# A change to a kernel

A Trainium2 kernel in raw Bass. Each change is traced through the code before it is run; then its result is given, and at the end why.

## The inputs

From the reference program:

~~~python
kernel_name = 'mk_xattn_ffn_d2_seqx_r8_ad4d0c'
~~~

The reference program's inputs, by name, type and shape:

~~~text
x: float32 [2, 512, 128]
ctx_1024: float32 [2, 77, 128]
mask_BxS2_bk0: bool [2, 77]
L0_xattn_Wq: float32 [128, 128]
L0_xattn_Wk: float32 [128, 128]
L0_xattn_Wv: float32 [128, 128]
L0_xattn_Wo: float32 [128, 128]
L0_ffn_W1: float32 [8, 512, 128]
L0_ffn_W2: float32 [8, 128, 512]
L0_ffn_Wr: float32 [8, 128]
L1_xattn_rms_scale: float32 [128]
L1_xattn_q_w: float32 [4, 128, 32]
L1_xattn_kv_w: float32 [2, 1, 128, 32]
L1_xattn_out_w: float32 [4, 32, 128]
L1_ffn_W: float32 [128, 128]
L1_ffn_Wp: float32 [32, 128]
L1_ffn_bp: float32 [32]
L1_ffn_sim: float32 [32, 4]
L1_ffn_temp: float32 [1]
L1_ffn_Wd0: float32 [1, 128]
L1_ffn_Wu0: float32 [128, 1]
L1_ffn_Wd1: float32 [2, 128]
L1_ffn_Wu1: float32 [128, 2]
L1_ffn_Wd2: float32 [4, 128]
L1_ffn_Wu2: float32 [128, 4]
L1_ffn_Wd3: float32 [8, 128]
L1_ffn_Wu3: float32 [128, 8]
~~~

## The kernel

This version passes the check below. Parts that the changes do not touch are left out, as marked.

~~~python
import concourse.bass as bass
from concourse import mybir
from contextlib import ExitStack
P = 128
B, S, D = 2, 512, 128
NT = S // P
TILES = B * NT
KC = 77
KCP = 80
H0, HD0 = 16, 8
GH = 4
G0 = H0 // GH
SETS = H0 // GH
VS = GH * HD0
VM = VS + GH + VS
VW = GH * (VM + HD0)
H1, HD1 = 4, 32
E, F = 8, 512
FC = F // P
E1 = 4
RANKS = [1, 2, 4, 8]
RSUM = sum(RANKS)
PROJ = 32
LAG = 4
NH = 2 * LAG
UE = B * FC
US = 2 * UE
PAIRS = E // 2
NEVER = -(2.0 ** 100)
CLAMP = 4.605170185988091
LAYERS = 4
def columns(*widths):
    out, at = {}, 0
    for name, n in widths:
        out[name] = slice(at, at + n)
        at += n
    return out, at
# ... lines 38 to 43 left out
def fused_layers(nc, x, ctx_nat, ctx_t, mask, c0, w0, c1, w1, moe, out):
# ... lines 45 to 47 left out
    ALU = mybir.AluOpType
    ACT = mybir.ActivationFunctionType
    AX = mybir.AxisListType
    with ExitStack() as ctx:
        def sb(name, shape, dt=fp32):
            return ctx.enter_context(nc.sbuf_tensor(name, shape, dt))
        def sem(name):
            return ctx.enter_context(nc.semaphore(name))
        def sems(name, n=B):
            return [sem(f"{name}{k}") for k in range(n)]
        PS = ctx.enter_context(nc.psum_tensor("PS", [P, 8, 512], fp32))
        C0s = sb("C0s", [P, C0W]); W0s = sb("W0s", [P, W0W])
        C1s = sb("C1s", [P, C1W]); W1s = sb("W1s", [P, W1W])
        ident = C0s[:, C0["ident"]]
        identr = sb("identr", [P, P], f32r)
        X = sb("X", [P, TILES, D])
        Z = sb("Z", [P, TILES, D])
        stats = sb("stats", [P, TILES, 6]); mv = sb("mv", [P, TILES, 2])
        rstd = sb("rstd", [P, TILES]); ve = sb("ve", [P, TILES]); mhalf = sb("mhalf", [P, TILES]); one = sb("one", [P, 1])
        ZT = sb("ZT", [P, B * S])
# ... lines 68 to 70 left out
        negm = sb("negm", [P, B, NT, G0, GH])
        mcat = sb("mcat", [P, B, NT, P], f32r)
        rs = sb("rs", [P, SETS, NT, GH])
        On = sb("On", [P, NT, D])
# ... lines 75 to 77 left out
        PT = shared[0:KC, 2464:5536].rearrange("p (u j n) -> p u j n", u=3, j=2)
        Osb = shared[0:VM, 5536:7584].rearrange("p (s n) -> p s n", s=SETS)
        Vp = sb("Vp", [P, B, SETS, VW], f32r)
        Zhi = sb("Zhi", [P, B * S], f32r); Zlo = sb("Zlo", [P, B * S], f32r)
        Wraw = sb("Wraw", [P, 2, 2, F]); Whi = sb("Whi", [P, 2, 2, F], f32r); Wlo = sb("Wlo", [P, 2, 2, F], f32r)
        Sf = sb("Sf", [P, LAG, S])
        Hhi = Qaug[:, :, :, :].rearrange("p b g n -> p (b g) n")
# ... lines 85 to 118 left out
        stats_ok = sems("stats_ok"); rstd_ok = sems("rstd_ok"); z_ok = sems("z_ok"); zt_ps = sems("zt_ps"); zt_ok = sems("zt_ok"); x_ok = sems("x_ok")
        consts = sem("consts"); idr_ok = sem("idr_ok"); kones = sem("kones"); gsel_ok = sem("gsel_ok")
        k_ps = sem("k_ps"); k_full = sem("k_full"); k_hi = sem("k_hi"); k_ok = sems("k_ok"); v_ps = sem("v_ps"); v_clear = sem("v_clear"); v_hi = sem("v_hi"); v_ok = sem("v_ok")
        q_ps = sem("q_ps"); q_hi = sem("q_hi"); q_ok = sem("q_ok")
        nat_ps = sem("nat_ps"); nat_max = sem("nat_max"); m_cat = sem("m_cat"); m_ps = sem("m_ps"); m_ok = sem("m_ok")
        sc_ps = sem("sc_ps"); exp_ok = sem("exp_ok"); pt_hi = sems("pt_hi"); pt_lo = sems("pt_lo"); pv_ok = sem("pv_ok"); acc_sb = sem("acc_sb")
        on_ps = sem("on_ps"); on_ok = sem("on_ok"); ont_ps = sem("ont_ps"); ont_ok = sem("ont_ok"); proj_ps = sem("proj_ps")
# ... lines 126 to 142 left out
        QBANK = (1, 2, 3, 0)
        QBANK1 = ((3, 2), (5, 4))
        BANKS = ((6, 7, 0, 1), (4, 5, 2, 3))
        def tiles(b):
            return slice(b * NT, (b + 1) * NT)
        def tokens(b):
            return slice(b * S, (b + 1) * S)
        block = ctx.enter_context(nc.Block())
        @block.sync
        def _(sp):
            def part(cols):
                return w0[:, cols]
            sp.dma_start(X[:, tiles(0), :], x_d[:, tiles(0), :]).then_inc(ld_x[0], 16)
            sp.dma_start(W0s[:, W0["q"]], part(W0["q"])).then_inc(ld_wq, 16)
            sp.dma_start(X[:, tiles(1), :], x_d[:, tiles(1), :]).then_inc(ld_x[1], 16)
            sp.dma_start(W0s[:, W0["v"].start:W0["o"].stop], part(slice(W0["v"].start, W0["o"].stop))).then_inc(ld_wvo, 16)
            sp.dma_start(C1s[:, :], c1).then_inc(ld_c1, 16)
            sp.dma_start(W1s[:, :], w1).then_inc(ld_w1, 16)
            sp.dma_start(ctxn[:, :, :], ctx_nat).then_inc(ld_ctxn, 16)
            sp.dma_start(maskw[:, :], mask).then_inc(ld_mask, 16)
            for k in range(2):
                sp.dma_start(Wraw[:, k, :, :], moe[k]).then_inc(ld_moe[k], 16)
            with sp.Fori(1, PAIRS) as i:
                for k in range(2):
                    sp.wait_ge(w_down[k], i)
                    sp.dma_start(Wraw[:, k, :, :], moe[2 * i + k]).then_inc(ld_moe[k], 16)
            for b in range(B):
                sp.wait_ge(x_ok[b], LAYERS)
                sp.dma_start(out_d[:, tiles(b), :], X[:, tiles(b), :]).then_inc(stored, 16)
            sp.wait_ge(stored, 16 * B)
        @block.gpsimd
        def _(pool):
            def link(ins, count=[0]):
                count[0] += 1
                ins.then_inc(pool_step, 1)
                pool.wait_ge(pool_step, count[0])
            def inverse_root(layer, b):
                pool.wait_ge(stats_ok[b], layer + 1)
                nc.gpsimd.tensor_tensor(rstd[:, tiles(b)], ve[:, tiles(b)], mhalf[:, tiles(b)], ALU.pow).then_inc(rstd_ok[b], 1)
                pool.wait_ge(rstd_ok[b], layer + 1)
            def split_weights(i, k, half, ready, n):
                pool.wait_ge(ld_moe[k], 16 * i + 16)
                if ready:
                    pool.wait_ge(*ready)
                hi, lo, raw = Whi[:, k, half, :], Wlo[:, k, half, :], Wraw[:, k, half, :]
                nc.gpsimd.tensor_tensor(hi, raw, one[:, :].broadcast_to([P, F]), ALU.mult).then_inc(w_hi, 1)
                pool.wait_ge(w_hi, 4 * i + n + 1)
                done = (w_up, w_down)[half][k]
                nc.gpsimd.tensor_tensor(lo, raw, hi.bitcast(fp32), ALU.subtract).then_inc(done, 1)
                pool.wait_ge(done, i + 1)
# ... lines 193 to 199 left out
            pool.wait_ge(ld_id, 16)
            nc.gpsimd.tensor_copy(identr[:, :], ident).then_inc(idr_ok, 1)
            pool.wait_ge(idr_ok, 1)
            inverse_root(0, 1)
            nc.gpsimd.memset(mcat[:, :, :, :].bitcast(fp32), 0.0).then_inc(consts, 1)
            pool.wait_ge(consts, 1)
            nc.gpsimd.memset(Hlo[:, :, :].bitcast(fp32), 0.0).then_inc(consts, 1)
            pool.wait_ge(consts, 2)
            nc.gpsimd.memset(more_parts[:, :, :].bitcast(fp32), 0.0).then_inc(consts, 1)
            pool.wait_ge(consts, 3)
            split_weights(0, 0, 0, None, 0)
            split_weights(0, 1, 0, None, 1)
# ... lines 212 to 217 left out
            def probs_low(u):
                pool.wait_ge(pt_hi[0], u + 1)
                nc.gpsimd.tensor_tensor(PTlo[u % 3][0:KC, 0, :], PT[:, u % 3, 0, :], PThi[u % 3][0:KC, 0, :].bitcast(fp32), ALU.subtract).then_inc(pt_lo[0], 1)
                pool.wait_ge(pt_lo[0], u + 1)
# ... lines 222 to 233 left out
            def gate_picker(i, k, ready):
                if ready:
                    pool.wait_ge(*ready)
                nc.gpsimd.tensor_tensor(gsel[:, k, :], C1s[0:2 * E, bass.ds(C1["gsel"].start + (2 * i + k) * P, P)],
                                        one[0:2 * E, :].broadcast_to([2 * E, P]), ALU.mult).then_inc(gsel_ok, 1)
                pool.wait_ge(gsel_ok, 2 * i + k + 1)
# ... lines 240 to 256 left out
            def proj_norms(b):
                pool.wait_ge(pss_ok, b + 1)
                nc.gpsimd.tensor_tensor(rn[:, b, :], ss[:, b, :], mhalf[:, 0:NT], ALU.pow).then_inc(prn_ok, 1)
                pool.wait_ge(prn_ok, b + 1)
# ... lines 261 to 265 left out
        def _(act):
# ... lines 267 to 270 left out
            def copy(to, source):
                return nc.scalar.activation(to, source, ACT.Copy)
            def zt_copy(layer, b, bank):
                act.wait_ge(zt_ps[b], layer + 1)
                copy(ZT[:, tokens(b)], PS[:, bank, :]).then_inc(zt_ok[b], 1)
            def q_high(b, g):
                act.wait_ge(q_ps, G0 * b + g + 1)
                copy(Qaug[0:96, b, g, :], PS[0:96, QBANK[g], :]).then_inc(q_hi, 1)
            def k_high(b):
                act.wait_ge(k_full, b + 1)
                copy(Kaug[0:96, b, :, :], Kf[:, b, :, :, :].rearrange("p g i k -> p g (i k)")).then_inc(k_hi, 1)
            def m_rows(b):
                act.wait_ge(m_ps, b + 1)
                for g in range(G0):
                    copy(Qaug[96:P, b, g, :], PS[32 * g:32 * g + 32, 4, :]).then_inc(m_ok, 1)
# ... lines 286 to 298 left out
            def acc_copy(b, s):
                act.wait_ge(pv_ok, 8 * b + 2 * (s + 1))
                if b:
                    act.wait_ge(on_ps, s + 1)
                copy(Osb[:, s, :], PS[0:VM, 6 + s % 2, :]).then_inc(acc_sb, 1)
            def out_copy(b, bank):
                act.wait_ge(ont_ps, b + 1)
                copy(OnT[:, :], PS[:, bank, :]).then_inc(ont_ok, 1)
            def z_split(b, bank):
                act.wait_ge(zt_ps[b], 2)
                copy(ZT[:, tokens(b)], PS[:, bank, :]).then_inc(zt_ok[b], 1)
                copy(Zhi[:, tokens(b)], PS[:, bank, :]).then_inc(z_hi, 1)
# ... lines 311 to 325 left out
            m_rows(0)
            act.wait_ge(consts, 3)
            for hp in range(8):
                exps(0, hp)
# ... lines 330 to 359 left out
            def half_tanh(b):
                act.wait_ge(margin, b + 1)
                nc.scalar.activation(gw[:, b, 0, :], gw[:, b, 0, :], ACT.Tanh, scale=0.5).then_inc(gw_ok, 1)
            def gate_rows(b):
                act.wait_ge(gt_ps, b + 1)
                copy(gT[:, tokens(b)], PS[0:2 * E, 7 - b, :]).then_inc(gt_ok, 1)
            def gate_copy(i, b):
                act.wait_ge(gate_ps, 4 * i + 2 * b + 1)
                act.wait_ge(y_used, 4 * i + 2 * b + 1)
                copy(Gs[:, 0, :], PS[:, 6, :]).then_inc(gate_sb[0], 1)
            for j in range(LAG):
                if j == 2:
                    half_tanh(0)
                    out_copy(1, 7)
                hidden(0, j, True)
            for j in range(US):
                hidden(j + LAG >= US, (j + LAG) % US, j + LAG < US)
# ... lines 377 to 397 left out
            def q1_high(b):
                act.wait_ge(q1_rot, b + 1)
                copy(Q1hi[:, tokens(b)], Qr[:, b, 0:S]).then_inc(q1_hi, 1)
            def exp1(b, t):
                act.wait_ge(sub1_ok[b], t + 1)
                nc.scalar.activation(Pn1[:, b, t, :], Pn1[:, b, t, :], ACT.Exp, scale=float(HD1) ** -0.5).then_inc(exp1_ok[b], 1)
            def turned_copy(b, t):
                act.wait_ge(tr1_ps[b], t + 1)
                if t >= 2:
                    act.wait_ge(pv1_ok[b], t - 1)
                copy(PT1[:, b, t % 2, :], PS[0:KC, BANKS[b][0], :]).then_inc(pt1_ok[b], 1)
            def out1_copy(b):
                act.wait_ge(ont1_ps, b + 1)
                copy(OnT1[:, b, :], PS[:, BANKS[b][3], :]).then_inc(ont1_ok, 1)
            def low_rank_exp(b):
                act.wait_ge(d_ok, b + 1)
                nc.scalar.activation(ex[:, b, :, :], ex[:, b, :, :], ACT.Exp).then_inc(ex_ok, 1)
            def gated_down_copy(b):
                act.wait_ge(gd_ps, b + 1)
                copy(gdT[:, b, :], PS[0:RSUM, BANKS[b][2], :]).then_inc(gdt_ok, 1)
# ... lines 418 to 446 left out
        def _(dve):
            def link(ins, count=[0]):
                count[0] += 1
                ins.then_inc(dve_step, 1)
                dve.wait_ge(dve_step, count[0])
# ... lines 452 to 462 left out
            def norm_apply(layer, b):
                dve.wait_ge(rstd_ok[b], layer + 1)
                for t in range(b * NT, (b + 1) * NT):
                    last = nc.vector.tensor_scalar(Z[:, t, :], X[:, t, :], mv[:, t, 0:1], rstd[:, t:t + 1],
                                                   ALU.subtract, ALU.mult)
                last.then_inc(z_ok[b], 1)
            def add_to_x(b, bank):
                nc.vector.tensor_tensor(X[:, tiles(b), :], PS[:, bank, :].rearrange("p (t d) -> p t d", d=D),
                                        X[:, tiles(b), :], ALU.add).then_inc(x_ok[b], 1)
            def k_block(b, g):
                dve.wait_ge(k_ps, g // 2 + 1)
                src = PS[0:96, 6 + g // 2, (g % 2) * B * KC + b * KC:(g % 2) * B * KC + (b + 1) * KC]
                ins = nc.vector.tensor_tensor(Kf[:, b, g, :, :], src.unsqueeze(1).broadcast_to([96, GH, KC]),
                                              C0s[0:96, C0["block"]].rearrange("p (i k) -> p i k", i=GH), ALU.mult)
                if g == G0 - 1:
                    ins.then_inc(k_full, 1)
            def k_low():
                dve.wait_ge(k_hi, 1)
                lo = Kaug[64:96, 0, :, :]
                nc.vector.tensor_tensor(lo, Kf[64:96, 0, :, :, :].rearrange("p g i k -> p g (i k)"), lo.bitcast(fp32), ALU.subtract).then_inc(k_ok[0], 1)
            def q_low(b, g):
                dve.wait_ge(q_hi, G0 * b + g + 1)
                lo = Qaug[32:64, b, g, :]
                nc.vector.tensor_tensor(lo, PS[32:64, QBANK[g], :], lo.bitcast(fp32), ALU.subtract).then_inc(q_ok, 1)
            def nat(b, n):
                u = 8 * b + n
                t, gp = n // 2, n % 2
                bank = (4, 6)[n % 2] if b == 0 else 4
                dve.wait_ge(nat_ps, u + 1)
                nc.vector.tensor_reduce(negm[:, b, t, 2 * gp:2 * gp + 2, :],
                                        PS[:, bank:bank + 2, 0:GH * KC].rearrange("p g (i k) -> p g i k", i=GH),
                                        AX.X, ALU.max, negate=True).then_inc(nat_max, 1)
            def max_parts(b):
                dve.wait_ge(nat_max, 8 * (b + 1))
                dve.wait_ge(consts, 1)
                parts = mcat[:, b, :, :].rearrange("p t (g c) -> p t g c", g=G0)
                for part in (0, 1):
                    for t in range(NT):
# ... lines 501 to 520 left out
            def v_low():
                dve.wait_ge(v_hi, B)
                for b in range(B):
                    heads = Vp[0:KC, b, :, :].rearrange("p s (i c) -> p s i c", i=GH)
                    nc.vector.tensor_tensor(heads[:, :, :, VS + GH:VS + GH + HD0], PS[0:KC, 5, b * D:(b + 1) * D].rearrange("p (s i c) -> p s i c", s=SETS, c=HD0),
                                            heads[:, :, :, 0:HD0].bitcast(fp32), ALU.subtract).then_inc(v_ok, 1)
            def probs_parts(u):
                if u == 0:
                    dve.wait_ge(consts, 3)
                dve.wait_ge(exp_ok, u + 1)
                if u >= 3:
# ... lines 532 to 536 left out
            def z_low(b, bank):
                dve.wait_ge(z_hi, b + 1)
                dve.wait_ge(zt_ok[b], 2)
                nc.vector.tensor_tensor(Zlo[:, tokens(b)], PS[:, bank, :], Zhi[:, tokens(b)].bitcast(fp32),
                                        ALU.subtract).then_inc(zsplit_ok, 1)
            def context_norms():
                dve.wait_ge(ld_ctxn, 16)
                link(nc.vector.tensor_tensor(mn[:, :, :], ctxn[:, :, :], ctxn[:, :, :], ALU.mult))
                link(nc.vector.reduce_sum(cstat[:, :], mn[:, :, :], AX.X))
                nc.vector.tensor_scalar(cstat[:, :], cstat[:, :], 1.0 / D, 1e-6, ALU.mult, ALU.add).then_inc(c_ss, 1)
# ... lines 547 to 556 left out
            def mask_rows():
                dve.wait_ge(ld_mask, 16)
                link(nc.vector.tensor_copy(keep[:, :, :], maskw[:, :].bitcast(u8).rearrange("p (b k) -> p b k", b=B)[:, :, 0:KC]))
                link(nc.vector.memset(onesf[:, :], 1.0))
                link(nc.vector.tensor_copy(onesr[:, :], onesf[:, :]))
                nc.vector.tensor_scalar(fill[:, :, :].rearrange("p b (i k) -> p b i k", i=H1), keep[:, :, :].unsqueeze(2).broadcast_to([1, B, H1, KC]),
                                        -1.0, -NEVER, ALU.add, ALU.mult).then_inc(fill_ok, 1)
            def context_rows():
                dve.wait_ge(c_rms, 1)
                for b in range(B):
                    last = nc.vector.tensor_scalar(mn[:, b, :], ctxn[:, b, :], crms[:, b:b + 1], None, ALU.mult)
                last.then_inc(mn_ok, 1)
# ... lines 569 to 576 left out
            def key_blocks():
                dve.wait_ge(kv1_read, 1)
                link(nc.vector.tensor_tensor(Kr[:, 0, :, :], Kr[:, 0, :, :], Kr[:, 1, :, :], ALU.add))
                link(nc.vector.tensor_tensor(Kb[:, :, :, :], Kr[:, 0, :, :].unsqueeze(2).broadcast_to([P, B, H1, KC]),
                                             C1s[:, C1["block"]].rearrange("p (i k) -> p i k", i=H1).unsqueeze(1).broadcast_to([P, B, H1, KC]), ALU.mult))
            def key_parts():
                whole = Kb[:, :, :, :].rearrange("p b i k -> p b (i k)")
                link(nc.vector.tensor_copy(Kbhi[:, :, :], whole))
                nc.vector.tensor_tensor(Kblo[:, :, :], whole, Kbhi[:, :, :].bitcast(fp32), ALU.subtract).then_inc(k1_ok, 1)
            def directions():
                dve.wait_ge(sim_rn, 1)
                dve.wait_ge(t_exp, 1)
                link(nc.vector.tensor_scalar(sims[:, :], sims[:, :], tscale[:, :], None, ALU.mult))
                link(nc.vector.tensor_tensor(simn[:, :, :], W1s[:, W1["sim"]].rearrange("p (e n) -> p e n", e=E1),
                                             sims[:, :].unsqueeze(2).broadcast_to([P, E1, PROJ]), ALU.mult))
# ... lines 592 to 644 left out
            def logits_copy(b, bank):
                dve.wait_ge(lg_ps, b + 1)
                nc.vector.tensor_copy(Lg[:, tiles(b), :], PS[:, bank, 0:NT * E].rearrange("p (t e) -> p t e", e=E)).then_inc(lg_read, 1)
                dve.wait_ge(lg_read, b + 1)
            def choose(b, n):
                def bc(ap):
                    return ap.unsqueeze(2).broadcast_to([P, NT, E])
# ... lines 652 to 657 left out
                link(nc.vector.tensor_tensor(tied, row, bc(top[:, b, n, :]), ALU.is_equal))
                link(nc.vector.tensor_tensor(tied, tied, C1s[:, C1["tie8"]].unsqueeze(1).broadcast_to([P, NT, E]), ALU.mult))
                link(nc.vector.tensor_reduce(tiem[:, tiles(b)], tied, AX.X, ALU.max))
                link(nc.vector.tensor_tensor(pick[:, b, n, :, :], tied, bc(tiem[:, tiles(b)]), ALU.is_equal))
            def weigh(b):
                def bc(ap):
                    return ap.unsqueeze(2).broadcast_to([P, NT, E])
                dve.wait_ge(gw_ok, b + 1)
                nc.vector.tensor_scalar(gw[:, b, 1, :], gw[:, b, 0, :], -0.5, 0.5, ALU.mult, ALU.add)
                link(nc.vector.tensor_scalar(gw[:, b, 0, :], gw[:, b, 0, :], 0.5, 0.5, ALU.mult, ALU.add))
                g = gate[:, tiles(b), :]
                nc.vector.tensor_tensor(g, pick[:, b, 0, :, :], bc(gw[:, b, 0, :]), ALU.mult)
                link(nc.vector.tensor_tensor(tie[:, tiles(b), :], pick[:, b, 1, :, :], bc(gw[:, b, 1, :]), ALU.mult))
                link(nc.vector.tensor_tensor(g, g, tie[:, tiles(b), :], ALU.add))
                link(nc.vector.tensor_copy(gcat[:, tiles(b), 0:E], g))
                nc.vector.tensor_tensor(gcat[:, tiles(b), E:2 * E], g, gcat[:, tiles(b), 0:E].bitcast(fp32), ALU.subtract).then_inc(gcat_ok, 1)
            def hidden_low(i, j):
                dve.wait_ge(h_hi, US * i + j + 1)
                nc.vector.tensor_tensor(Hlo[:, j % NH, :], Sf[:, j % LAG, :], Hhi[:, j % NH, :].bitcast(fp32), ALU.subtract).then_inc(h_ok, 1)
            def gated(i, n):
                b, k = n // 2, n % 2
                if k == 0:
                    dve.wait_ge(gate_sb[0], 2 * i + b + 1)
                else:
                    dve.wait_ge(gate_ps, 4 * i + n + 1)
                    nc.vector.tensor_copy(Gs[:, 1, :], PS[:, 7, :]).then_inc(gate_sb[1], 1)
                    dve.wait_ge(gate_sb[1], 2 * i + b + 1)
                dve.wait_ge(down_ok, US * i + FC * (n + 1))
                nc.vector.tensor_tensor(Yg[:, :], PS[:, 4 + k, :], Gs[:, k, :], ALU.mult).then_inc(y_used, 1)
                dve.wait_ge(y_used, 4 * i + n + 3)
                acc = Yacc[:, tokens(b)]
                nc.vector.tensor_tensor(acc, acc, Yg[:, :], ALU.add).then_inc(y_added, 1)
                dve.wait_ge(y_added, 4 * i + n + 1)
            normalise(1, 0, 4)
            logits_copy(0, 4)
            choose(0, 0)
            normalise(1, 1, 6)
            choose(0, 1)
            hidden_low(0, 0)
            hidden_low(0, 1)
            weigh(0)
            hidden_low(0, 2)
            dve.wait_ge(proj_ps, 2)
            add_to_x(1, 6)
            norm_stats(1, 1)
            hidden_low(0, 3)
            for j in range(US):
                hidden_low(j + LAG >= US, (j + LAG) % US)
                if j == 0:
                    norm_apply(1, 1)
                if j == 3:
                    gated(0, 0)
                    z_low(1, 0)
                    logits_copy(1, 3)
                if j == 5:
                    choose(1, 0)
                if j == 6:
                    choose(1, 1)
                if j == 7:
                    gated(0, 1)
                if j == 10:
                    weigh(1)
                if j == 14:
                    gated(0, 2)
                if j == 15:
                    gated(0, 3)
                    directions()
            with dve.Fori(1, PAIRS - 1) as i:
                for j in range(US):
                    hidden_low(i + (j + LAG) // US, (j + LAG) % US)
                    if j % FC == FC - 1:
                        gated(i, j // FC)
            for j in range(US):
                if j + LAG < US:
                    hidden_low(PAIRS - 1, j + LAG)
                if j % FC == FC - 1:
                    gated(PAIRS - 1, j // FC)
                if j == 9:
                    dve.wait_ge(y_ps, 1)
                    add_to_x(0, BANKS[0][1])
                    norm_stats(2, 0)
                if j == 10:
                    norm_apply(2, 0)
            def rotate(b):
                for n, table in enumerate(("qcos", "qsin")):
                    dve.wait_ge(q1_ps, 2 * b + n + 1)
                    last = nc.vector.tensor_tensor(Qr[:, b, n * S:(n + 1) * S], PS[:, QBANK1[b][n], :], C1s[:, C1[table]], ALU.mult)
                link(last)
                nc.vector.tensor_tensor(Qr[:, b, 0:S], Qr[:, b, 0:S], Qr[:, b, S:2 * S], ALU.add).then_inc(q1_rot, 1)
            def q1_low(b):
                dve.wait_ge(q1_hi, b + 1)
                nc.vector.tensor_tensor(Q1lo[:, tokens(b)], Qr[:, b, 0:S], Q1hi[:, tokens(b)].bitcast(fp32), ALU.subtract).then_inc(q1_ok, 1)
            def subtract_max(b, t):
                dve.wait_ge(nat1_ps[b], t + 1)
                got = PS[:, BANKS[b][2 + t % 2], 0:H1 * KC].rearrange("p (i k) -> p i k", i=H1)
                link(nc.vector.tensor_reduce(mx1[:, b, t, :], got, AX.X, ALU.max))
                nc.vector.tensor_tensor(Pn1[:, b, t, :].rearrange("p (i k) -> p i k", i=H1), got,
                                        mx1[:, b, t, :].unsqueeze(2).broadcast_to([P, H1, KC]), ALU.subtract).then_inc(sub1_ok[b], 1)
            def sums(b, t):
                dve.wait_ge(exp1_ok[b], t + 1)
                return nc.vector.reduce_sum(rs1[:, b, t, :], Pn1[:, b, t, :].rearrange("p (i k) -> p i k", i=H1), AX.X)
            def reciprocals(b):
                link(sums(b, NT - 1))
                link(nc.vector.reciprocal(rs1[:, b, :, :], rs1[:, b, :, :]))
            def normalise1(b):
                dve.wait_ge(pv1_ok[b], NT)
                nc.vector.tensor_tensor(On1[:, b, :, :].rearrange("p t (h d) -> p t h d", d=HD1),
                                        PS[:, BANKS[b][1], :].rearrange("p (t h d) -> p t h d", t=NT, h=H1),
                                        rs1[:, b, :, :].unsqueeze(3).broadcast_to([P, NT, H1, HD1]), ALU.mult).then_inc(on1_ok[b], 1)
            def residual1(b):
                dve.wait_ge(proj1_ps, b + 1)
                add_to_x(b, BANKS[b][1])
            def bc4(ap):
                return ap.unsqueeze(2).broadcast_to([P, NT, E1])
            def project(b):
                dve.wait_ge(pd_ps, b + 1)
                got = PS[:, BANKS[b][3], 0:NT * (PROJ + RSUM)].rearrange("p (t c) -> p t c", t=NT)
                link(nc.vector.tensor_tensor(pj[:, b, :, :], got[:, :, 0:PROJ], W1s[:, W1["bp"]].unsqueeze(1).broadcast_to([P, NT, PROJ]), ALU.add))
                link(nc.vector.tensor_tensor(sq[:, b, :, 0, :], pj[:, b, :, :], pj[:, b, :, :], ALU.mult))
                link(nc.vector.reduce_sum(ss[:, b, :], sq[:, b, :, 0, :], AX.X))
                nc.vector.tensor_scalar_max(ss[:, b, :], ss[:, b, :], 1e-24).then_inc(pss_ok, 1)
                nc.vector.tensor_copy(dn[:, b, :, :], got[:, :, PROJ:PROJ + RSUM])
            def match(b):
                link(nc.vector.tensor_tensor(sq[:, b, :, :, :], pj[:, b, :, :].unsqueeze(2).broadcast_to([P, NT, E1, PROJ]),
                                             simn[:, :, :].unsqueeze(1).broadcast_to([P, NT, E1, PROJ]), ALU.mult))
                link(nc.vector.reduce_sum(lg[:, b, :, :], sq[:, b, :, :, :], AX.X))
            def margins(b):
                dve.wait_ge(prn_ok, b + 1)
                link(nc.vector.tensor_tensor(lg[:, b, :, :], lg[:, b, :, :], bc4(rn[:, b, :]), ALU.mult))
                link(nc.vector.reduce_max(mx[:, b, :], lg[:, b, :, :], AX.X))
                nc.vector.tensor_tensor(ex[:, b, :, :], lg[:, b, :, :], bc4(mx[:, b, :]), ALU.subtract).then_inc(d_ok, 1)
            def choose_one(b):
                link(nc.vector.tensor_tensor(eq[:, b, :, :], lg[:, b, :, :], bc4(mx[:, b, :]), ALU.is_equal))
                link(nc.vector.tensor_tensor(eq[:, b, :, :], eq[:, b, :, :], C1s[:, C1["tie4"]].unsqueeze(1).broadcast_to([P, NT, E1]), ALU.mult))
                link(nc.vector.reduce_max(mx[:, b, :], eq[:, b, :, :], AX.X))
                link(nc.vector.tensor_tensor(eq[:, b, :, :], eq[:, b, :, :], bc4(mx[:, b, :]), ALU.is_equal))
                dve.wait_ge(ex_ok, b + 1)
                link(nc.vector.reduce_sum(lw[:, b, :], ex[:, b, :, :], AX.X))
                link(nc.vector.reciprocal(lw[:, b, :], lw[:, b, :]))
                link(nc.vector.tensor_tensor(eq[:, b, :, :], eq[:, b, :, :], bc4(lw[:, b, :]), ALU.mult))
                c = 0
                for e, r in enumerate(RANKS):
                    part = dn[:, b, :, c:c + r]
                    last = nc.vector.tensor_tensor(part, part, eq[:, b, :, e:e + 1].broadcast_to([P, NT, r]), ALU.mult)
                    c += r
                last.then_inc(gd_ok, 1)
            def finish(b):
                dve.wait_ge(f_ps, b + 1)
                add_to_x(b, BANKS[b][1])
            def second_residual():
                dve.wait_ge(y_ps, 2)
                add_to_x(1, BANKS[1][1])
            rotate(0)
            second_residual()
            q1_low(0)
            norm_stats(2, 1)
            norm_apply(2, 1)
            subtract_max(0, 0)
            subtract_max(0, 1)
            sums(0, 0)
            subtract_max(0, 2)
            sums(0, 1)
            subtract_max(0, 3)
            sums(0, 2)
            reciprocals(0)
            rotate(1)
            q1_low(1)
            normalise1(0)
            subtract_max(1, 0)
            sums(1, 0)
            subtract_max(1, 1)
            residual1(0)
            norm_stats(3, 0)
            subtract_max(1, 2)
            sums(1, 1)
            subtract_max(1, 3)
            norm_apply(3, 0)
            sums(1, 2)
            reciprocals(1)
            normalise1(1)
            project(0)
            residual1(1)
            norm_stats(3, 1)
            match(0)
            margins(0)
            norm_apply(3, 1)
            choose_one(0)
            project(1)
            match(1)
            finish(0)
            margins(1)
            choose_one(1)
            finish(1)
        @block.tensor
        def _(pe):
            def transposes(layer, b, bank):
                pe.wait_ge(z_ok[b], layer + 1)
                for t in range(NT):
                    last = nc.tensor.transpose(PS[:, bank, t * P:(t + 1) * P], Z[:, b * NT + t, :], ident)
                last.then_inc(zt_ps[b], 1)
            def q_proj(b, g):
                pe.wait_ge(zt_ok[b], 1)
                if b:
                    pe.wait_ge(q_ok, g + 1)
                nc.tensor.matmul(PS[0:96, QBANK[g], :], W0s[:, W0["q"]][:, 96 * g:96 * g + 96],
                                 ZT[:, tokens(b)], start=True, stop=True).then_inc(q_ps, 1)
            def nat(b, n):
                t, gp = n // 2, n % 2
                if b == 0:
                    bank = (4, 6)[n % 2]
                    if n < 2:
                        pe.wait_ge(q_ok, 2 * n + 2)
                    if n >= 2:
                        pe.wait_ge(nat_max, n - 1)
                else:
                    bank = 4
                    pe.wait_ge(nat_max, 8 + n)
                for g in (2 * gp, 2 * gp + 1):
                    last = nc.tensor.matmul(PS[:, bank + g % 2, 0:GH * KC], Qaug[0:96, b, g, t * P:(t + 1) * P],
                                            Kaug[0:96, b, g, :], start=True, stop=True)
                last.then_inc(nat_ps, 1)
            def max_rows(b):
                pe.wait_ge(m_cat, b + 1)
                pe.wait_ge(idr_ok, 1)
                for t in range(NT):
                    last = nc.tensor.matmul(PS[:, 4, t * P:(t + 1) * P], mcat[:, b, t, :], identr[:, :], start=True, stop=True)
                last.then_inc(m_ps, 1)
            def scores(b, hp):
                u = 8 * b + hp
                if hp % 2 == 0:
                    pe.wait_ge(m_ok, G0 * b + hp // 2 + 1)
                if u >= 2:
                    pe.wait_ge(exp_ok, u - 1)
                for j in range(2):
                    g, i = (2 * hp + j) // GH, (2 * hp + j) % GH
                    last = nc.tensor.matmul(PS[0:KC, 2 * (u % 2) + j, :], Kaug[:, b, g, i * KC:(i + 1) * KC],
                                            Qaug[:, b, g, :], start=True, stop=True)
                last.then_inc(sc_ps, 1)
            def values(b, hp):
                u, s = 8 * b + hp, hp // 2
                pe.wait_ge(pt_lo[0], u + 1)
                pe.wait_ge(pt_lo[1], u + 1)
                if hp % 2 == 0 and SETS * b + s >= 2:
                    pe.wait_ge(acc_sb, SETS * b + s - 1)
                for j in range(2):
                    i = (2 * hp + j) % GH
                    stationary = Vp[:, b, s, VM * i:VM * (i + 1)]
                    nc.tensor.matmul(PS[0:VM, 6 + s % 2, :], stationary, PThi[u % 3][:, j, :], start=(i == 0), stop=False)
                    last = nc.tensor.matmul(PS[0:VM, 6 + s % 2, :], stationary, PTlo[u % 3][:, j, :], start=False, stop=(i == GH - 1))
                last.then_inc(pv_ok, 1)
            def out_turn(b, s, bank):
                pe.wait_ge(acc_sb, SETS * b + s + 1)
                for t in range(NT):
                    at = 72 * t + (VS + GH) * (s % 2)
                    last = nc.tensor.matmul(PS[:, bank, at:at + VS + GH], Osb[:, s, t * P:(t + 1) * P], C0s[0:VM, C0["fold"]], start=True, stop=True)
                last.then_inc(on_ps, 1)
            def out_back(b, bank):
                pe.wait_ge(on_ok, 2 * b + 2)
                for t in range(NT):
                    last = nc.tensor.transpose(PS[:, bank, t * P:(t + 1) * P], On[:, t, :], ident)
                last.then_inc(ont_ps, 1)
            def out_proj(b, bank):
                pe.wait_ge(ont_ok, b + 1)
                for t in range(NT):
                    last = nc.tensor.matmul(PS[:, bank, t * P:(t + 1) * P], OnT[:, t * P:(t + 1) * P], W0s[:, W0["o"]],
                                            start=True, stop=True)
                last.then_inc(proj_ps, 1)
            def router(b, bank):
                pe.wait_ge(zt_ok[b], 2)
                for t in range(NT):
                    last = nc.tensor.matmul(PS[:, bank, t * E:(t + 1) * E], ZT[:, b * S + t * P:b * S + (t + 1) * P], W1s[:, W1["r"]], start=True, stop=True)
                last.then_inc(lg_ps, 1)
            pe.wait_ge(ld_wk, 16)
            pe.wait_ge(ld_ctx, 16)
            for g in range(G0):
                last = nc.tensor.matmul(PS[0:96, 6 + g // 2, (g % 2) * B * KC:(g % 2 + 1) * B * KC],
                                        W0s[:, W0["k"]][:, 96 * g:96 * g + 96], ctxT[:, :], start=True, stop=True)
                if g % 2:
                    last.then_inc(k_ps, 1)
            pe.wait_ge(ld_id, 16)
            transposes(0, 0, 0)
            pe.wait_ge(ld_wq, 16)
            for g in range(G0):
                q_proj(0, g)
            pe.wait_ge(ld_wvo, 16)
            for b in range(B):
                last = nc.tensor.matmul(PS[0:KC, 5, b * D:(b + 1) * D], ctxT[:, b * KC:(b + 1) * KC], W0s[:, W0["v"]],
                                        start=True, stop=True)
            last.then_inc(v_ps, 1)
            transposes(0, 1, 4)
            pe.wait_ge(k_ok[0], 1)
            pe.wait_ge(zt_ok[1], 1)
            pe.wait_ge(v_ok, B)
            for n in range(8):
                if n == 1:
                    pe.wait_ge(k_full, 2)
                nat(0, n)
                if n % 2:
                    q_proj(1, n // 2)
            max_rows(0)
            pe.wait_ge(q_ok, 2 * G0)
            pe.wait_ge(kones, 1)
            pe.wait_ge(k_ok[1], 1)
            for hp in range(8):
                scores(0, hp)
                if hp == 0:
                    pe.wait_ge(m_ok, G0)
                nat(1, hp)
                if hp >= 3:
                    values(0, hp - 3)
            values(0, 5)
            values(0, 6)
            max_rows(1)
            out_turn(0, 0, 5)
            out_turn(0, 1, 5)
            values(0, 7)
            for hp in range(8):
                scores(1, hp)
                if hp >= 3:
                    values(1, hp - 3)
                if hp == 1:
                    pe.wait_ge(on_ok, 1)
                    out_turn(0, 2, 5)
                    out_turn(0, 3, 5)
                if hp == 2:
                    out_back(0, 5)
                if hp == 0:
                    pe.wait_ge(m_ok, 2 * G0)
                    pe.wait_ge(mn_ok, 1)
                    for b in range(B):
                        last = nc.tensor.transpose(PS[:, 4, b * KC:(b + 1) * KC], mn[:, b, :], ident[0:KC, 0:KC])
                    last.then_inc(mn_ps, 1)
                if hp == 1:
                    pe.wait_ge(w1s_ok, 1)
                    pe.wait_ge(mnt_ok, 1)
                    for n, name in enumerate(("k", "krot")):
                        nc.tensor.matmul(PS[:, 4, n * B * KC:(n + 1) * B * KC], W1s[:, W1[name]], mnT[:, :, :].rearrange("p b k -> p (b k)"), start=True, stop=True)
                    at = 2 * B * KC
                    for b in range(B):
                        last = nc.tensor.matmul(PS[0:KC, 4, at + b * HD1:at + (b + 1) * HD1], mnT[:, b, :], W1s[:, W1["v"]], start=True, stop=True)
                    last.then_inc(kv1_ps, 1)
                if hp == 3:
                    pe.wait_ge(kv1_read, 1)
                    out_proj(0, 4)
                if hp == 6:
                    transposes(1, 0, 5)
                if hp == 7:
                    out_turn(1, 0, 4)
            values(1, 5)
            values(1, 6)
            out_turn(1, 1, 4)
            values(1, 7)
            pe.wait_ge(on_ok, 3)
            router(0, 4)
            def gate_rows(b):
                pe.wait_ge(gcat_ok, b + 1)
                for t in range(NT):
                    last = nc.tensor.matmul(PS[0:2 * E, 7 - b, t * P:(t + 1) * P], gcat[:, b * NT + t, :], identr[:, :], start=True, stop=True)
                last.then_inc(gt_ps, 1)
            def gate_spread(i, n):
                b, k = n // 2, n % 2
                if b == 0:
                    pe.wait_ge(gsel_ok, 2 * i + k + 1)
                nc.tensor.matmul(PS[:, 6 + k, :], gsel[:, k, :], gT[:, tokens(b)], start=True, stop=True).then_inc(gate_ps, 1)
            def three(to, half, k, c, right_hi, right_lo, start, stop):
                hi, lo = Whi[:, k, half, c * P:(c + 1) * P], Wlo[:, k, half, c * P:(c + 1) * P]
                nc.tensor.matmul(to, hi, right_hi, start=start, stop=False)
                nc.tensor.matmul(to, lo, right_hi, start=False, stop=False)
                return nc.tensor.matmul(to, hi, right_lo, start=False, stop=stop)
            def up(i, j, first=False):
                b, k, c = j // (2 * FC), j // FC % 2, j % FC
                if b == 0 and c == 0:
                    pe.wait_ge(w_up[k], i + 1)
                if not first:
                    pe.wait_ge(silu_ok, US * i + j - LAG + 1)
                three(PS[:, j % LAG, :], 0, k, c, Zhi[:, tokens(b)], Zlo[:, tokens(b)], True, True).then_inc(h_ps, 1)
            def down(i, j):
                b, k, c = j // (2 * FC), j // FC % 2, j % FC
                if b == 0 and c == 0:
                    pe.wait_ge(w_down[k], i + 1)
                pe.wait_ge(h_ok, US * i + j + 1)
                if c == 0:
                    pe.wait_ge(y_used, 4 * i + j // FC + 1)
                three(PS[:, 4 + k, :], 1, k, c, Hhi[:, j % NH, :], Hlo[:, j % NH, :], c == 0, c == FC - 1).then_inc(down_ok, 1)
            pe.wait_ge(zsplit_ok, 1)
            pe.wait_ge(exp_ok, 16)
            up(0, 0, True)
            out_turn(1, 2, 6)
            out_turn(1, 3, 6)
            up(0, 1, True)
            up(0, 2, True)
            up(0, 3, True)
            out_back(1, 7)
            pe.wait_ge(lg_read, 1)
            down(0, 0)
            out_proj(1, 6)
            for j in range(US):
                if j:
                    down(0, j)
                if j == 7:
                    pe.wait_ge(silu_ok, 2 * FC)
                    router(1, 3)
                    pe.wait_ge(zsplit_ok, 2)
                    for n in range(2 * FC, 2 * FC + LAG):
                        if n % LAG == 3:
                            pe.wait_ge(lg_read, 2)
                        up(0, n)
                elif not LAG <= j < 2 * FC:
                    up(j + LAG >= US, (j + LAG) % US)
                if j == 2:
                    gate_rows(0)
                if j == 4:
                    pe.wait_ge(gt_ok, 1)
                    pe.wait_ge(x_ok[1], 1)
                    gate_spread(0, 0)
                if j == 5:
                    pe.wait_ge(silu_ok, LAG + 1)
                    transposes(1, 1, 0)
                if j == 6:
                    gate_spread(0, 1)
                if j == 13:
                    gate_rows(1)
                if j == 14:
                    pe.wait_ge(gt_ok, 2)
                    gate_spread(0, 2)
                if j == 15:
                    gate_spread(0, 3)
            with pe.Fori(1, PAIRS - 1) as i:
                for j in range(US):
                    down(i, j)
                    up(i + (j + LAG) // US, (j + LAG) % US)
                    if j % FC == 1:
                        gate_spread(i, j // FC)
            def y_back(b, bank):
                pe.wait_ge(y_added, 4 * PAIRS - 2 * (1 - b))
                for t in range(NT):
                    last = nc.tensor.transpose(PS[:, bank, t * P:(t + 1) * P], Yacc[:, b * S + t * P:b * S + (t + 1) * P], ident)
                last.then_inc(y_ps, 1)
            for j in range(US):
                down(PAIRS - 1, j)
                if j + LAG < US:
                    up(PAIRS - 1, j + LAG)
                if j % FC == 1 and j < 13:
                    gate_spread(PAIRS - 1, j // FC)
                if j == 10:
                    y_back(0, BANKS[0][1])
                if j == 13:
                    pe.wait_ge(x_ok[0], 2)
                    gate_spread(PAIRS - 1, 3)
                if j == 14:
                    pe.wait_ge(silu_ok, PAIRS * US - FC + 1)
                    transposes(2, 0, 0)
            def q1_proj(b, n):
                pe.wait_ge(zt_ok[b], 3)
                pe.wait_ge(x_ok[b], 2)
                nc.tensor.matmul(PS[:, QBANK1[b][n], :], W1s[:, W1[("q", "qrot")[n]]], ZT[:, tokens(b)], start=True, stop=True).then_inc(q1_ps, 1)
            def nat1(b, t):
                if t == 0:
                    pe.wait_ge(q1_ok, b + 1)
                    pe.wait_ge(fill_ok, 1)
                    pe.wait_ge(k1_ok, 1)
                    if b:
                        pe.wait_ge(q1_rot, 1)
                if t >= 2:
                    pe.wait_ge(sub1_ok[b], t - 1)
                to = PS[:, BANKS[b][2 + t % 2], 0:H1 * KC]
                at = slice(b * S + t * P, b * S + (t + 1) * P)
                nc.tensor.matmul(to, Q1hi[:, at], Kbhi[:, b, :], start=True, stop=False)
                nc.tensor.matmul(to, Q1hi[:, at], Kblo[:, b, :], start=False, stop=False)
                nc.tensor.matmul(to, Q1lo[:, at], Kbhi[:, b, :], start=False, stop=False)
                nc.tensor.matmul(to, onesr[:, :], fill[:, b, :], start=False, stop=True).then_inc(nat1_ps[b], 1)
            def turn(b, t):
                pe.wait_ge(exp1_ok[b], t + 1)
                if t:
                    pe.wait_ge(pt1_ok[b], t)
                elif b == 0:
                    pe.wait_ge(y_used, 4 * PAIRS + 2)
                for h in range(H1):
                    last = nc.tensor.transpose(PS[0:KC, BANKS[b][0], h * P:(h + 1) * P], Pn1[:, b, t, h * KC:(h + 1) * KC], ident)
                last.then_inc(tr1_ps[b], 1)
            def values1(b, t):
                pe.wait_ge(pt1_ok[b], t + 1)
                for h in range(H1):
                    at = t * P + h * HD1
                    last = nc.tensor.matmul(PS[:, BANKS[b][1], at:at + HD1], PT1[:, b, t % 2, h * P:(h + 1) * P],
                                            V1[:, b, :], start=True, stop=True)
                last.then_inc(pv1_ok[b], 1)
            def out1_back(b):
                pe.wait_ge(on1_ok[b], 1)
                for t in range(NT):
                    last = nc.tensor.transpose(PS[:, BANKS[b][3], t * P:(t + 1) * P], On1[:, b, t, :], ident)
                last.then_inc(ont1_ps, 1)
            def out1_proj(b):
                pe.wait_ge(ont1_ok, b + 1)
                for t in range(NT):
                    last = nc.tensor.matmul(PS[:, BANKS[b][1], t * P:(t + 1) * P], OnT1[:, b, t * P:(t + 1) * P], W1s[:, W1["o"]], start=True, stop=True)
                last.then_inc(proj1_ps, 1)
            def projections(b):
                pe.wait_ge(zt_ok[b], 4)
                w = PROJ + RSUM
                for t in range(NT):
                    last = nc.tensor.matmul(PS[:, BANKS[b][3], t * w:(t + 1) * w], ZT[:, b * S + t * P:b * S + (t + 1) * P], W1s[:, W1["pd"]], start=True, stop=True)
                last.then_inc(pd_ps, 1)
            def gated_down_rows(b):
                pe.wait_ge(gd_ok, b + 1)
                for t in range(NT):
                    last = nc.tensor.transpose(PS[0:RSUM, BANKS[b][2], t * P:(t + 1) * P], dn[:, b, t, :], ident)
                last.then_inc(gd_ps, 1)
            def base_product(b):
                pe.wait_ge(x_ok[b], 3)
                for t in range(NT):
                    nc.tensor.matmul(PS[:, BANKS[b][1], t * P:(t + 1) * P], ZT[:, b * S + t * P:b * S + (t + 1) * P], W1s[:, W1["base"]], start=(t == 0), stop=False)
            def last_product(b):
                pe.wait_ge(gdt_ok, b + 1)
                for t in range(NT):
                    last = nc.tensor.matmul(PS[:, BANKS[b][1], t * P:(t + 1) * P], gdT[:, b, t * P:(t + 1) * P], W1s[0:RSUM, W1["up"]], start=False, stop=(t == NT - 1))
                last.then_inc(f_ps, 1)
            pe.wait_ge(silu_ok, PAIRS * US)
            q1_proj(0, 0)
            q1_proj(0, 1)
            y_back(1, BANKS[1][1])
            nat1(0, 0)
            nat1(0, 1)
            transposes(2, 1, BANKS[1][0])
            nat1(0, 2)
            turn(0, 0)
            nat1(0, 3)
            q1_proj(1, 0)
            turn(0, 1)
            values1(0, 0)
            q1_proj(1, 1)
            turn(0, 2)
            values1(0, 1)
            turn(0, 3)
            values1(0, 2)
            values1(0, 3)
            nat1(1, 0)
            out1_back(0)
            nat1(1, 1)
            out1_proj(0)
            turn(1, 0)
            nat1(1, 2)
            turn(1, 1)
            values1(1, 0)
            nat1(1, 3)
            turn(1, 2)
            values1(1, 1)
            transposes(3, 0, BANKS[0][0])
            turn(1, 3)
            values1(1, 2)
            values1(1, 3)
            out1_back(1)
            projections(0)
            out1_proj(1)
            base_product(0)
            transposes(3, 1, BANKS[1][0])
            gated_down_rows(0)
            projections(1)
            last_product(0)
            base_product(1)
            gated_down_rows(1)
            last_product(1)
def kernel(**inputs):
    import numpy as np
    import concourse.bacc as bacc
    from concourse.bass_utils import run_bass_kernel_spmd as run
    a = {k: np.asarray(v) for k, v in inputs.items()}
    f4 = np.float32
    def pack(cols, width, **parts):
        out = np.zeros((P, width), f4)
        for name, (row, part) in parts.items():
            out[row:row + part.shape[0], cols[name]] = part
        return out
    row = np.arange(P)
    def block_mask(rows, per, heads):
        m = np.zeros((rows, heads, KC), f4)
        m[np.arange(rows), (np.arange(rows) // per) % heads, :] = 1
        return m.reshape(rows, -1)
    ones = np.zeros((32, GH, KC), f4)
    for i in range(GH):
        ones[i, i] = 1
        ones[GH + i, i] = 1
    fold = np.concatenate([np.eye(VS + GH, dtype=f4), np.eye(VS, VS + GH, dtype=f4)])
    c0 = pack(C0, C0W, ident=(0, np.eye(P, dtype=f4)), block=(0, block_mask(96, HD0, GH)),
              ones=(96, ones.reshape(32, -1)), fold=(0, fold))
    half = HD1 // 2
    timescale = np.power(f4(10000.0), f4(2.0 / HD1) * np.arange(half, dtype=f4)).astype(f4)
    def rope(pos):
        rad = pos.astype(f4)[None, :] / timescale[:, None]
        sin, cos = np.sin(rad), np.cos(rad)
        return np.tile(np.concatenate([cos, cos]), (H1, 1)), np.tile(np.concatenate([-sin, sin]), (H1, 1))
    qcos, qsin = rope(np.arange(KC, KC + S))
    kcos, ksin = rope(np.arange(KC))
    gsel = np.zeros((2 * E, E, P), f4)
    for e in range(E):
        gsel[e, e] = 1
        gsel[E + e, e] = 1
    c1 = pack(C1, C1W, qcos=(0, qcos), qsin=(0, qsin), kcos=(0, kcos), ksin=(0, ksin), block=(0, block_mask(P, HD1, H1)),
              gsel=(0, gsel.reshape(2 * E, -1)),
              tie8=(0, np.tile(np.arange(E, 0, -1, dtype=f4), (P, 1))), tie4=(0, np.tile(np.arange(E1, 0, -1, dtype=f4), (P, 1))))
    def thrice(w):
        w = w.T.reshape(D, G0, 1, GH * HD0)
        return np.broadcast_to(w, (D, G0, 3, GH * HD0)).reshape(D, -1)
    w0 = pack(W0, W0W, k=(0, thrice(a["L0_xattn_Wk"])), q=(0, thrice(a["L0_xattn_Wq"])),
              v=(0, a["L0_xattn_Wv"].T), o=(0, a["L0_xattn_Wo"].T))
    qw = a["L1_xattn_q_w"].transpose(1, 0, 2)
    swap = np.r_[half:HD1, 0:half]
    kw = a["L1_xattn_kv_w"][0, 0]
    downs = np.concatenate([a[f"L1_ffn_Wd{i}"] for i in range(E1)], 0).T
    ups = np.concatenate([a[f"L1_ffn_Wu{i}"] for i in range(E1)], 1).T
    w1 = pack(W1, W1W, r=(0, a["L0_ffn_Wr"].T), q=(0, qw.reshape(D, -1)), qrot=(0, qw[:, :, swap].reshape(D, -1)),
              k=(0, np.tile(kw, (1, H1))), krot=(0, np.tile(kw[:, swap], (1, H1))), v=(0, a["L1_xattn_kv_w"][1, 0]),
              o=(0, a["L1_xattn_out_w"].reshape(D, D)), rms=(0, a["L1_xattn_rms_scale"][:, None]),
              pd=(0, np.concatenate([a["L1_ffn_Wp"].T, downs], 1)), base=(0, a["L1_ffn_W"].T), up=(0, ups),
              bp=(0, np.tile(a["L1_ffn_bp"], (P, 1))), sim=(0, np.tile(a["L1_ffn_sim"].T.reshape(1, -1), (P, 1))),
              temp=(0, np.tile(a["L1_ffn_temp"], (P, 1))))
    up = a["L0_ffn_W1"].transpose(0, 2, 1)
    down = a["L0_ffn_W2"].reshape(E, D, FC, P).transpose(0, 3, 2, 1).reshape(E, P, FC * D)
    mask = np.zeros((B, KCP), np.bool_)
    mask[:, :KC] = a["mask_BxS2_bk0"]
    arrays = {
        "x": a["x"], "ctx_nat": a["ctx_1024"].transpose(1, 0, 2), "ctx_t": a["ctx_1024"].transpose(2, 0, 1).reshape(D, B * KC),
        "mask": mask.view(np.uint32).reshape(1, -1),
        "c0": c0, "w0": w0, "c1": c1, "w1": w1, "moe": np.concatenate([up, down], 2),
    }
    arrays = {k: np.ascontiguousarray(v) for k, v in arrays.items()}
    nc = bacc.Bacc("TRN2", target_bir_lowering=False, num_devices=1)
    args = [nc.dram_tensor(n, v.shape, mybir.dt.from_np(v.dtype), kind="ExternalInput").ap() for n, v in arrays.items()]
    args.append(nc.dram_tensor("out", (B, S, D), mybir.dt.float32, kind="ExternalOutput").ap())
    fused_layers(nc, *args)
    return run(nc, [arrays], core_ids=[0]).results[0]["out"]
~~~

## The check

Each version is built for the chip and then run in the instruction-level simulator with its race detector on. The run must end, and the outputs must be finite and agree with the reference within bounds. A version can fail by a data race, a semaphore race, a deadlock, NaN or inf, wrong values, a read of memory that it has not written, or a refusal by the build. The simulator fills memory that was never written with NaN and refuses most reads of bytes that still belong to an earlier tile.

## Change 1, to the kernel above

~~~diff
--- before.py
+++ after.py
@@ -850,6 +850,9 @@
             finish(1)
         @block.tensor
         def _(pe):
+            def keep_clock(n, bank, moving):
+                for _ in range(n):
+                    nc.tensor.matmul(PS[:, bank, :], identr[:, :], moving, start=True, stop=True)
             def transposes(layer, b, bank):
                 pe.wait_ge(z_ok[b], layer + 1)
                 for t in range(NT):
@@ -954,7 +957,10 @@
                 nat(0, n)
                 if n % 2:
                     q_proj(1, n // 2)
+            pe.wait_ge(nat_max, 7)
+            keep_clock(6, 5, mcat[:, 1, :, :])
             max_rows(0)
+            keep_clock(3, 5, mcat[:, 1, :, :])
             pe.wait_ge(q_ok, 2 * G0)
             pe.wait_ge(kones, 1)
             pe.wait_ge(k_ok[1], 1)
@@ -1176,6 +1182,7 @@
             q1_proj(0, 0)
             q1_proj(0, 1)
             y_back(1, BANKS[1][1])
+            keep_clock(16, 1, Whi[:, 0, 0, :])
             nat1(0, 0)
             nat1(0, 1)
             transposes(2, 1, BANKS[1][0])
@@ -1191,31 +1198,43 @@
             turn(0, 3)
             values1(0, 2)
             values1(0, 3)
+            keep_clock(3, 0, Whi[:, 0, 0, :])
             nat1(1, 0)
             out1_back(0)
             nat1(1, 1)
+            keep_clock(2, 0, Whi[:, 0, 0, :])
             out1_proj(0)
             turn(1, 0)
             nat1(1, 2)
+            keep_clock(2, 0, Whi[:, 0, 0, :])
             turn(1, 1)
             values1(1, 0)
             nat1(1, 3)
+            keep_clock(2, 0, Whi[:, 0, 0, :])
             turn(1, 2)
             values1(1, 1)
             transposes(3, 0, BANKS[0][0])
+            keep_clock(2, 0, Whi[:, 0, 0, :])
             turn(1, 3)
             values1(1, 2)
             values1(1, 3)
+            keep_clock(3, 0, Whi[:, 0, 0, :])
             out1_back(1)
             projections(0)
+            keep_clock(2, 0, Whi[:, 0, 0, :])
             out1_proj(1)
             base_product(0)
+            keep_clock(12, 0, Whi[:, 0, 0, :])
             transposes(3, 1, BANKS[1][0])
+            keep_clock(4, 0, Whi[:, 0, 0, :])
             gated_down_rows(0)
+            keep_clock(3, 6, Whi[:, 0, 0, :])
             projections(1)
             last_product(0)
             base_product(1)
+            keep_clock(14, 6, Whi[:, 0, 0, :])
             gated_down_rows(1)
+            keep_clock(4, 6, Whi[:, 0, 0, :])
             last_product(1)
 def kernel(**inputs):
     import numpy as np
~~~

### Trace

1. The hunks.
 - Hunk 1 adds `keep_clock(n, bank, moving)`: n matmuls on `identr`, each writing all 128 partitions and 512 columns of one PSUM bank, with no increment and no wait.
 - Hunk 2 adds `pe.wait_ge(nat_max, 7)`, six matmuls into bank 5 with moving `mcat[:, 1, :, :]` before `max_rows(0)`, and three more after it.
 - Hunk 3 adds sixteen matmuls into bank 1 from `Whi[:, 0, 0, :]` after `y_back(1, BANKS[1][1])`.
 - Hunk 4 adds groups into bank 0 from `values1(0, 3)` up to `gated_down_rows(0)`, and three groups into bank 6 after it. Nothing is removed.

2. Operands. `identr` is [128, 128] f32r, `Whi[:, 0, 0, :]` is [128, 512] f32r, and `mcat[:, 1, :, :]` is [128, 4, 128] f32r, 512 columns per partition. The output is 512 fp32, 2048 bytes, exactly one bank, which the Trainium skill's PSUM page allows for one matmul. TensorE reads SBUF and writes PSUM. The moving pattern of `mcat` has two free dimensions while the output slice has one; the counts agree at 512, and no printed line shows a refusal. That point stays a small uncertainty.

3. Bank 5 at hunk 2: may an engine still read it? `nat(0, n)` uses `bank = (4, 6)[n % 2]`, writing `bank + g % 2`. Thus n = 0, 2, 4, 6 use banks 4 and 5, and n = 1, 3, 5, 7 use 6 and 7. DVE's `nat` increments `nat_max` once per reduce. At 7, reduces 0 to 6 are complete, and n = 6 was the last to read bank 5. The reduce still in flight, n = 7, reads 6 and 7. The V product also lay in bank 5; `pe.wait_ge(v_ok, B)` precedes the loop and `v_low` is its last printed reader. The bank is free at 7.

4. Can the wait hang? PE has issued `nat(0, 7)` already, and DVE's `nat` itself waits only for `nat_ps`, for u = 0 to 6. Inside `nat(0, 7)` PE itself waited for `nat_max` 6. Nothing DVE needs for reduce 6 lies behind the new wait in printed code. All `nat_max` increments come from DVE in order, so no other increment can meet the wait.

5. Bank 5 afterwards. `max_rows(0)` writes bank 4. The next bank 5 writer is `nat(1, 0)`, on the same PE queue. The Trainium skill's TensorE page states that matmuls start and complete in program order. Each added matmul has start and stop set, so it leaves no group open. Closed.

6. `identr` in hunk 2: the first group stands before `max_rows(0)`, which holds `pe.wait_ge(idr_ok, 1)`. Is the read ordered anyway? Pool runs `tensor_copy(identr...)`, `pool.wait_ge(idr_ok, 1)`, then `inverse_root(0, 1)`, which increments `rstd_ok[1]`. DVE's `norm_apply(0, 1)` waits `rstd_ok[1]` at 1 and increments `z_ok[1]`. PE's `transposes(0, 1, 4)` waits `z_ok[1]` at 1, before the `nat` loop. The chain runs from the finished copy to PE, so `identr` is ordered.

7. `mcat[:, 1, :, :]` in hunk 2: who writes it before the read? Pool's `memset(mcat[:, :, :, :].bitcast(fp32), 0.0).then_inc(consts, 1)` is the initial writer of both halves. It follows `inverse_root(0, 1)`, so the chain of step 6 ends before it: `rstd_ok[1]` is incremented ahead of the memset. In the passing code PE reads `mcat[:, b]` only after `pe.wait_ge(m_cat, b + 1)`, and `max_parts` has `dve.wait_ge(consts, 1)`, which covers the memset.

8. Does some other wait reach `consts` 1 before the first group? The PE waits up to that point are on loads, `z_ok`, `zt_ok`, `q_ok`, `v_ok`, `k_ok[0]`, `k_full` and `nat_max`.
 - `nat_max` 7 comes from DVE reduces whose only wait is `nat_ps`. The printed `consts` waits on DVE are in `max_parts`, after `nat_max` 8, and in `probs_parts(0)`.
 - On ACT the printed wait is `act.wait_ge(consts, 3)`, after `m_rows(0)`, which needs `m_ps` from `max_rows(0)`.
 - `zt_copy`, `q_high` and `k_high` wait on PE or DVE signals only.
 - `v_clear` has its increment in lines left out, as do parts of the ACT and DVE call orders. The printed Pool stretch from the `identr` copy through the `consts` memsets to `split_weights(0, 1, 0, None, 1)` contains no `v_clear`; behind that stretch Pool would first wait for `ld_moe`.

 On printed lines nothing orders the memset before the six reads. Pool and PE are separate queues.

9. Concretely: PE may pass `nat_max` 7 with `consts` still 0, and then reads bytes Pool is writing or has not written. The memset covers 1024 fp32 per partition, and on a likely schedule it is finished early, so values would be harmless and the bank is not read before `nat(1, 0)` overwrites it. The pair is still an unordered write and read of the same SBUF bytes.

10. Group two, `keep_clock(3, 5, ...)` after `max_rows(0)`: PE has waited `m_cat` 1, and DVE reached that after `consts` 1, so this one is ordered after the memset. For the later write, `max_parts(1)` waits `nat_max` 16, which needs `nat(1, 7)` on PE, behind both groups. No write-after-read trouble.

11. Hunk 3, bank 1. Its last writers are the `up` matmuls with j % 4 = 1; `pe.wait_ge(silu_ok, PAIRS * US)` precedes, and the passing `up` reuses the banks under the same semaphore. The body of `hidden` is left out. `QBANK1[0]` is (3, 2), `y_back(1, ...)` uses 5, and `nat1(0, 1)` overwrites bank 1 later on PE with start=True.

12. `Whi[:, 0, 0, :]`: PE waited `w_up[0]` at i + 1 = 4 in the last pair, after `split_weights` completed both halves of the split. Whether another name shares these bytes lies in left-out lines, as does the rest of Pool's weight order; no printed line writes them later.

13. Hunk 4, bank 0. Layer-2 `nat1(0, 0)` and `nat1(0, 2)` write it. `turn(0, 2)` waits `exp1_ok[0]` 3, which follows `sub1_ok[0]` 3, so DVE's bank 0 reads are over before the first group. A middle group, after `nat1(1, 2)`, meets only banks 2 to 6. The last, four matmuls after `transposes(3, 1, 4)`, precedes `gated_down_rows(0)`, which writes bank 0 on the same queue. ACT's `gated_down_copy(0)` waits `gd_ps` and then reads; the added code has moved to bank 6 by then.

14. Bank 6. `transposes(3, 0, 6)` is read by ACT; `projections(0)` waits `zt_ok[0]` 4, which ACT posts with that copy. All three bank 6 groups come after it, and no later code reads bank 6. Both `base_product` to `last_product` groups accumulate in banks 7 and 5, so no start flag from banks 0 or 6 clears their bits.

15. Weighing. The banks, the wait and the later operands hold on printed lines. The one fault is the first six matmuls of hunk 2, whose moving operand `mcat[:, 1]` is read with no edge from Pool's memset. A read of NaN bytes would need an unusually late memset and ranks lower. A hidden edge through `v_clear` or another left-out line is the main way to a pass. The forecast is a data race on `mcat` between Pool and TensorE.

Verdict before the run: it fails with a data race (chance of passing: 24 in 100).

### Result

The version failed with a data race.

~~~text
RaceCondition: Single-core race (core 0)
READ(mcat) without proper synchronization with prior op WRITE(mcat) which is Pool instruction #16, but this READ is only synchronized with Pool instructions through #15.
Prior Instruction I-111 :  PL Memset wait:S[rstd_ok1]>=1 out=[dt.float32@mcat_set:[[1024, 128], [1, 1024]]] mode=Const constant=0  update:S[consts]++1
Current Instruction I-1879 :  PE Matmult wait:S[nat_max]>=7 out=[dt.float32@PS_set+2560:[[4096, 128], [1, 512]]] in=[dt.float32r@mcat_set+512:[[1024, 128], [1, 512]], dt.float32r@identr_set:[[128, 128], [1, 128]]] start_tensor_calc=True stop_tensor_calc=True tile_size=(128, 128) tile_position=(0, 0) 
~~~

## Trying a fix

Steps 7 to 9 found it. WRITE(mcat) is Pool's memset, instruction #16, I-111, which increments `consts`; I-1879 is a matmul of `keep_clock(6, 5, ...)`, waiting only for `nat_max` 7 and reading `mcat` at offset 512. PE must wait for `consts` 1 there.

~~~diff
--- before.py
+++ after.py
@@ -959,4 +959,5 @@
                     q_proj(1, n // 2)
             pe.wait_ge(nat_max, 7)
+            pe.wait_ge(consts, 1)
             keep_clock(6, 5, mcat[:, 1, :, :])
             max_rows(0)
~~~

`consts` reaches 1 when the memset of all of `mcat` completes, so all six reads follow it. Pool orders its increments 2 and 3 after the first, so they do not race with the wait. The memset needs only `rstd_ok[1]`, which PE's earlier work already required, so no deadlock is expected. The remaining risk is a second fault in the later bank 1, 0 or 6 groups, hidden by the early stop; the printed waits cover their banks and `Whi`. Chance of passing: 87 in 100.

The patched version passed the check.

The run confirms that the memset edge was the missing piece and that the full check passes; the patched version was not run on a chip. The patch cures the fault and keeps every added group. It gives up only the overlap of the first six fillers with the memset, which `max_rows(0)` already had to follow through `m_cat`. The forecast's "the printed waits cover their banks and `Whi`" partly guesses: `hidden` and Pool's later weight order are left out.

## Why change 1 failed

The deciding rule comes from the message and the code: a TensorE read of SBUF bytes that Pool writes needs a wait reaching that write. Before the change, TensorE read `mcat` only in `max_rows`, behind `pe.wait_ge(m_cat, b + 1)`, and DVE's `max_parts` had waited for the memset.

On a chip the engines are unsynchronized, so an overlap is possible. Yet the products land in bank 5, which no printed line reads before `nat(1, 0)` overwrites it with `start=True`; wrong output is unlikely, not run.

The trace in hindsight. The forecast was right, and for the right cause. Steps 7 and 8 decided it, and the message names the pair they left unordered.

Step 13 is too narrow in "meets only banks 2 to 6": DVE's `residual1(0)` may still read bank 7 beside the group after `nat1(1, 2)`. That does no harm, since the group writes bank 0.

The doubt about left-out lines, `v_clear` included, is settled: no hidden edge orders the memset. The doubt in step 2 over the moving pattern is settled for the build, since the matmul in the message shows it as 512 contiguous elements. Steps 11 and 12 rested on left-out lines; the patched version keeps those groups and passed the check with all of them together.

To carry over. When filler matmuls are added ahead of a buffer's usual first use, find the writes of the operand that come before the new read, an initial memset included. Check that the waits on the reader's engine, directly or through other engines, reach the completion of those writes and not only of an instruction before them.
